# A change to a kernel

A Trainium2 kernel in Tile for eight cores. Each change is traced through the code before it is run; then its result is given, and at the end why.

## The inputs

From the reference program:

~~~python
kernel_name = 'mk_prb_d1_jaxref_r8_792660'
~~~

The reference program's inputs, by name, type and shape, before any split over the cores:

~~~text
L0_attn_resid: bfloat16 [4, 1024, 256]
L0_attn_norm_w: bfloat16 [256]
L0_attn_skip_w: bfloat16 [512, 256]
L0_attn_in_w: bfloat16 [512, 256]
L0_attn_conv_w: bfloat16 [512, 4]
L0_attn_conv_b: bfloat16 [512]
L0_attn_wd1: bfloat16 [128, 512]
L0_attn_wd2: bfloat16 [512, 128]
L0_attn_wd2_b: bfloat16 [512]
L0_attn_wB: bfloat16 [16, 512]
L0_attn_wC: bfloat16 [16, 512]
L0_attn_A_log: bfloat16 [512, 16]
L0_attn_W_D: bfloat16 [512]
L0_attn_out_w: bfloat16 [256, 512]
L0_ffn_Wr: bfloat16 [256, 8]
L0_ffn_W1: bfloat16 [8, 256, 512]
L0_ffn_V1: bfloat16 [8, 256, 512]
L0_ffn_W2: bfloat16 [8, 512, 256]
~~~

## The kernel

This version passes the check below.

~~~python
import concourse.bass as bass
import concourse.tile as tile
from concourse import mybir
from concourse.libnrt import PhysicalAddress, get_dma_mask_from_physical, logical_to_physical_core_id
F32 = mybir.dt.float32
BF16 = mybir.dt.bfloat16
U32 = mybir.dt.uint32
I32 = mybir.dt.int32
ACT = mybir.ActivationFunctionType
ALU = mybir.AluOpType
AX = mybir.AxisListType
ET = mybir.EngineType
L = 1024
D = 256
E = 512
EH = 256
N = 16
NE = 8
FF = 512
EPS = 1e-5
CHUNKS = [(0, 256), (256, 512), (768, 256)]
NCH = len(CHUNKS)
NG = 4
NB = 15
def input_shard_spec():
    return {
        "L0_attn_resid": (("core_a", "core_b"), None, None),
        "L0_attn_skip_w": ("hbm", None),
        "L0_attn_wd2": ("hbm", None),
        "L0_attn_wd2_b": ("hbm",),
        "L0_attn_A_log": ("hbm", None),
        "L0_attn_W_D": ("hbm",),
    }
def kernel(tc, ins, outs):
    from contextlib import ExitStack
    with ExitStack() as st:
        _body(tc, ins, outs, st)
def _body(tc, ins, outs, st):
    nc = tc.nc
    out = outs[0]
    x_in = ins["L0_attn_resid"]
    pid = nc.partition_id()
    j = pid % 2
    def pool(name, bufs=1):
        return st.enter_context(tc.sbuf_pool(name=name, bufs=bufs))
    def psum(name, bufs):
        return st.enter_context(tc.psum_pool(name=name, bufs=bufs))
    cp = pool("const")
    sm = pool("small", 1)
    dap = pool("dap", 10)
    hp = pool("hp", 4)
    hpp = pool("hpp", 5)
    mp = pool("moe", 3)
    slp = pool("slp", 6)
    xsp = pool("xsp", 2)
    wep = pool("wep", 4)
    cbp = pool("cbp", 5)
    dgp = pool("dgp", 10)
    dr = st.enter_context(tc.tile_pool(name="dram", bufs=1, space=bass.MemoryType.DRAM))
    ps_mm = psum("psmm", 3)
    ps_b = psum("psb", 3)
    ps_y = psum("psy", 1)
    yrecv = [cp.tile([128, 2, n // 2], BF16, name=f"yrecv{c}") for c, (t0, n) in enumerate(CHUNKS)]
    gath = [dr.tile([8, n // 2, D], BF16, name=f"gath{c}") for c, (t0, n) in enumerate(CHUNKS)]
    ident = cp.tile([128, 128], BF16, name="ident")
    zero = cp.tile([128, 512], BF16, name="zero")
    nc.vector.memset(zero[:], 0.0)
    nc.gpsimd.memset(ident[:], 1.0)
    nc.gpsimd.affine_select(out=ident[:], in_=ident[:], compare_op=ALU.is_equal, fill=0.0,
                            base=0, pattern=[[-1, 128]], channel_multiplier=1)
    cc = st.enter_context(tc.collective(
        replica_groups=[list(range(8))],
        shared_outs=[t[:] for t in yrecv] + [t[:] for t in gath],
        sems=2 * NCH))
    st.enter_context(tc.manual_schedule(engines={ET.PE, ET.Activation, ET.DVE, ET.Pool}))
    def ctile(shape, dt, name):
        return cp.tile(shape, dt, name=name)
    dma = nc.sync.dma_start
    adma = nc.scalar.dma_start
    xa = ctile([128, 8, D], BF16, "xa")
    xv = x_in[0].rearrange("(i p) d -> p i d", p=128)
    inw = ctile([128, 4, D], BF16, "inw")
    nw = ctile([128, 2], BF16, "nw")
    cw = ctile([128, 4, 4], BF16, "cw")
    alog = ctile([128, 2, N], BF16, "alog")
    cb = ctile([128, 4], BF16, "cb")
    wd1 = ctile([128, E], BF16, "wd1")
    wbc = ctile([32, E], BF16, "wbc")
    wd2 = ctile([128, 2, 128], BF16, "wd2")
    wd2b = ctile([128, 2], BF16, "wd2b")
    skw = ctile([128, 2, D], BF16, "skw")
    wD = ctile([128, 2], BF16, "wD")
    xo = ctile([128, 4, D], BF16, "xo")
    wr = ctile([128, 2, NE], BF16, "wr")
    outw = ctile([128, 2, E], BF16, "outw")
    dma(out=xa[:, 0:2, :], in_=xv[:, 0:2, :])
    adma(out=inw[:], in_=ins["L0_attn_in_w"].rearrange("(i p) d -> p i d", p=128))
    dma(out=cw[:], in_=ins["L0_attn_conv_w"].rearrange("(i p) k -> p i k", p=128))
    adma(out=alog[:], in_=ins["L0_attn_A_log"].rearrange("(i p) n -> p i n", p=128))
    dma(out=nw[:], in_=ins["L0_attn_norm_w"].rearrange("(k p) -> p k", p=128))
    dma(out=wd1[:], in_=ins["L0_attn_wd1"][:, :])
    dma(out=wbc[0:16, :], in_=ins["L0_attn_wB"][:, :])
    dma(out=wbc[16:32, :], in_=ins["L0_attn_wC"][:, :])
    dma(out=wd2[:], in_=ins["L0_attn_wd2"].rearrange("(i p) r -> p i r", p=128))
    dma(out=cb[:], in_=ins["L0_attn_conv_b"].rearrange("(i p) -> p i", p=128))
    dma(out=xa[:, 2:8, :], in_=xv[:, 2:8, :])
    dma(out=wd2b[:], in_=ins["L0_attn_wd2_b"].rearrange("(i p) -> p i", p=128))
    for c, (t0, n) in enumerate(CHUNKS):
        k = n // 256
        i0 = t0 // 256
        dma(out=xo[:, i0:i0 + k, :],
            in_=x_in[0, bass.ds(j * (n // 2) + t0, n // 2), :].rearrange("(i p) d -> p i d", p=128))
    dma(out=skw[:], in_=ins["L0_attn_skip_w"].rearrange("(i p) d -> p i d", p=128))
    dma(out=wD[:], in_=ins["L0_attn_W_D"].rearrange("(i p) -> p i", p=128))
    dma(out=wr[:], in_=ins["L0_ffn_Wr"].rearrange("(k p) e -> p k e", p=128))
    dma(out=outw[:], in_=ins["L0_attn_out_w"].rearrange("(i p) e -> p i e", p=128))
    dcw = ctile([128, 4, 4, 128], BF16, "dcw")
    def prep_dcw():
        for i in range(4):
            nc.gpsimd.affine_select(out=dcw[:, i, :, :], in_=cw[:, i, :].unsqueeze(2).to_broadcast([128, 4, 128]),
                                    compare_op=ALU.is_equal, fill=0.0, base=0, pattern=[[0, 4], [-1, 128]], channel_multiplier=1)
    irep = ctile([128, 128, NG], BF16, "irep")
    def prep_irep():
        nc.gpsimd.memset(irep[:], 1.0)
        nc.gpsimd.affine_select(out=irep[:], in_=irep[:], compare_op=ALU.is_equal, fill=0.0,
                                base=0, pattern=[[-1, 128], [0, NG]], channel_multiplier=1)
    ones = ctile([128, 128], BF16, "ones")
    nc.vector.memset(ones[:], 1.0)
    iota8 = ctile([128, 4, 8], F32, "iota8")
    thr = ctile([128, NE, 4], F32, "thr")
    iob = ctile([1, NB, NE], F32, "iob")
    tri = ctile([128, 128], BF16, "tri")
    def prep_router():
        for e in range(8):
            nc.gpsimd.memset(iota8[:, :, e:e + 1], float(e))
        for k in range(4):
            nc.gpsimd.memset(thr[:, :, k:k + 1], 128.0 * k + 0.5)
        for k in range(NB):
            nc.gpsimd.memset(iob[:, k:k + 1, :], k + 0.5)
        nc.gpsimd.memset(tri[:], 1.0)
        nc.gpsimd.affine_select(out=tri[:], in_=tri[:], compare_op=ALU.is_gt, fill=0.0,
                                base=0, pattern=[[1, 128]], channel_multiplier=-1)
    xs_d = dr.tile([NB * 128, D], BF16, name="xs_d")
    y_d = dr.tile([NB * 128, D], BF16, name="y_d")
    fill = []
    ZW = 1032
    zd = dr.tile([8, 128 * ZW], BF16, name="zd")
    def fill_zd(q):
        dma(out=zd[2 * q:2 * q + 2, :].rearrange("a f -> (a f)").rearrange("(p f) -> p f", p=128).rearrange("p (k f) -> p k f", f=344),
            in_=zero[:, 0:344].unsqueeze(1).to_broadcast([128, 6, 344]))
    def fill_xs():
        fill.append(dma(out=xs_d[:].rearrange("(b p) d -> p b d", p=128),
                        in_=zero[:, 0:D].unsqueeze(1).to_broadcast([128, NB, D])))
    xin = ctile([128, 4, 3 + L], BF16, "xin")
    nc.gpsimd.memset(xin[:, :, 0:3], 0.0)
    rot = {"k": 0, "seq": [(ps_mm, "mm")] * 3 + [(ps_y, "py1")]}
    def banks(*seq):
        rot["seq"] = list(seq)
    def bank():
        rot["k"] += 1
        return rot["seq"][rot["k"] % len(rot["seq"])]
    def mm512():
        p, tag = bank()
        return p.tile([128, 512], F32, name="mm", tag=tag)
    def mmb():
        p, tag = bank()
        return p.tile([128, 1024], BF16, name="mmb", tag=tag)
    pw = ps_y.tile([128, 512], F32, name="pw", tag="py0")
    def warm(k):
        for _ in range(k):
            nc.tensor.matmul(pw[:], lhsT=zero[:, 0:128], rhs=zero[:], start=True, stop=True)
    warm(9)
    negA = ctile([128, 2, N], F32, "negA")
    def prep_negA():
        nc.scalar.activation(negA[:], alog[:], ACT.Exp)
        nc.vector.tensor_scalar(negA[:], negA[:], -1.0, None, op0=ALU.mult)
    mva = ctile([128, 8, 2], F32, "mva")
    s12 = ctile([128, 8], F32, "s12")
    rnT = ctile([128, 2, L], BF16, "rnT")
    rn = xa
    def stats(mv, xt, i):
        stt = sm.tile([128, nc.vector.BN_STATS_DIM], F32, name=f"bnst{i % 2}")
        nc.vector.bn_stats(stt[:], xt[:, i, :])
        nc.vector.bn_aggr(mv[:, i, :], stt[:])
    def front_stats(b0, b1):
        for i in range(b0, b1):
            stats(mva, xa, i)
    mhalf = ctile([128, 8], F32, "mhalf")
    nc.gpsimd.memset(mhalf[:], -0.5)
    def rsqrt(dst, var, scale, eps):
        nc.vector.tensor_scalar(dst, var, scale, eps, op0=ALU.mult, op1=ALU.add)
        nc.gpsimd.tensor_tensor(dst, dst, mhalf[:, 0:dst.shape[1]], op=ALU.pow)
    def front_sd(b0, b1):
        rsqrt(s12[:, b0:b1], mva[:, b0:b1, 1], 1.0 + EPS, EPS * EPS)
    def front_rn(b0, b1):
        for i in range(b0, b1):
            nc.vector.tensor_scalar(rn[:, i, :], xa[:, i, :], mva[:, i, 0:1], s12[:, i:i + 1],
                                    op0=ALU.subtract, op1=ALU.mult)
    def front_ln_b(b0, b1):
        pt = mmb()
        w = (b1 - b0) * 128
        for kk in range(2):
            for i in range(b0, b1):
                o = kk * w + (i - b0) * 128
                nc.tensor.transpose(pt[:, o:o + 128], rn[:, i, kk * 128:(kk + 1) * 128], ident[:])
        src = pt[:, 0:2 * w].rearrange("p (k t) -> p k t", k=2)
        if b0 in (0, 2):
            nc.vector.tensor_copy(rnT[:, :, b0 * 128:b1 * 128], src)
        else:
            nc.scalar.copy(rnT[:, :, b0 * 128:b1 * 128], src)
    nwf = ctile([128, 2], F32, "nwf")
    cbf = ctile([128, 4], F32, "cbf")
    wd2bf = ctile([128, 2], F32, "wd2bf")
    inwT = ctile([128, 2, E], BF16, "inwT")
    skwT = ctile([128, 2, EH], BF16, "skwT")
    wd1T = ctile([128, 4, 128], BF16, "wd1T")
    wbcT = ctile([128, 4, 32], BF16, "wbcT")
    wd2T = ctile([128, EH], BF16, "wd2T")
    dwD = ctile([128, 2, 128], BF16, "dwD")
    def prep_inw():
        for kk in range(2):
            pt = mmb()
            for i in range(4):
                nc.tensor.transpose(pt[:, i * 128:(i + 1) * 128], inw[:, i, kk * 128:(kk + 1) * 128], ident[:])
            if kk == 0:
                nc.scalar.activation(inwT[:, kk, :], pt[:, 0:512], ACT.Copy, scale=nwf[:, kk:kk + 1])
            else:
                nc.vector.tensor_scalar(inwT[:, kk, :], pt[:, 0:512], nwf[:, kk:kk + 1], None, op0=ALU.mult)
    def prep_wd():
        pt = mmb()
        for i in range(4):
            nc.tensor.transpose(pt[:, i * 128:(i + 1) * 128], wd1[:, i * 128:(i + 1) * 128], ident[:])
            nc.tensor.transpose(pt[:, 512 + i * 32:512 + (i + 1) * 32], wbc[:, i * 128:(i + 1) * 128], ident[0:32, 0:32])
        nc.vector.tensor_copy(wd1T[:].rearrange("p i r -> p (i r)"), pt[:, 0:512])
        nc.vector.tensor_copy(wbcT[:].rearrange("p i r -> p (i r)"), pt[:, 512:640])
        pt = mmb()
        for i in range(2):
            nc.tensor.transpose(pt[:, i * 128:(i + 1) * 128], wd2[:, i, :], ident[:])
        nc.vector.tensor_copy(wd2T[:], pt[:, 0:256])
        nc.vector.tensor_copy(cbf[:], cb[:])
        nc.vector.tensor_copy(wd2bf[:], wd2b[:])
        nc.gpsimd.affine_select(out=dwD[:], in_=wD[:].unsqueeze(2).to_broadcast([128, 2, 128]),
                                compare_op=ALU.is_equal, fill=0.0, base=0, pattern=[[0, 2], [-1, 128]], channel_multiplier=1)
    def prep_skip():
        pt = mmb()
        for kk in range(2):
            for i in range(2):
                nc.tensor.transpose(pt[:, (2 * kk + i) * 128:(2 * kk + i + 1) * 128],
                                    skw[:, i, kk * 128:(kk + 1) * 128], ident[:])
        for kk in range(2):
            nc.scalar.activation(skwT[:, kk, :], pt[:, kk * 256:256 + kk * 256], ACT.Copy, scale=nwf[:, kk:kk + 1])
    carry = ctile([128, N, 2], F32, "carry")
    cdram = dr.tile([N, L], BF16, name="cdram")
    ctt = ctile([16, 512], BF16, "ctt")
    class Front:
        pass
    ft = {}
    def ftile(c, shape, dt, name):
        key = (name, c % 2)
        if key not in ft:
            ft[key] = pool(f"ft_{name}{c % 2}")
        return ft[key].tile(shape, dt, name=f"{name}{c % 2}")
    def front_steps(c):
        t0, n = CHUNKS[c]
        nb = n // 128
        fr = Front()
        fr.c = c
        steps = []
        evac = nc.vector.tensor_copy if c == 0 else nc.scalar.copy
        meng = nc.gpsimd if c == 2 else nc.vector
        def alloc():
            fr.xc = ftile(c, [128, 4, n], BF16, "xc")
            fr.g = ftile(c, [128, 2, n], BF16, "g")
            fr.r = ftile(c, [128, n], BF16, "r")
            fr.dl = ftile(c, [128, 2, n], F32, "dl")
            fr.ct = ctt[:, 0:n]
            fr.cbc = []
            fr.dg = []
            fr.bn = ftile(c, [128, nb, N], BF16, "bn")
            fr.u = ftile(c, [128, 2, n], BF16, "u")
            fr.uT = ftile(c, [128, nb, EH], BF16, "uT")
        def inproj(i):
            if i == 0:
                alloc()
            p = mm512()
            for kk in range(2):
                nc.tensor.matmul(p[:, 0:n], lhsT=inwT[:, kk, i * 128:(i + 1) * 128], rhs=rnT[:, kk, t0:t0 + n],
                                 start=kk == 0, stop=kk == 1)
            if c == 0 and i % 2 == 0:
                nc.vector.tensor_copy(xin[:, i, 3 + t0:3 + t0 + n], p[:, 0:n])
            else:
                nc.scalar.copy(xin[:, i, 3 + t0:3 + t0 + n], p[:, 0:n])
        def conv(i):
            p = mm512()
            for k in range(4):
                nc.tensor.matmul(p[:, 0:n], lhsT=dcw[:, i, k, :], rhs=xin[:, i, t0 + k:t0 + k + n],
                                 start=k == 0, stop=k == 3)
            nc.scalar.activation(fr.xc[:, i, :], p[:, 0:n], ACT.Silu, bias=cbf[:, i:i + 1])
        def skip(i):
            p = mm512()
            for kk in range(2):
                nc.tensor.matmul(p[:, 0:n], lhsT=skwT[:, kk, i * 128:(i + 1) * 128], rhs=rnT[:, kk, t0:t0 + n],
                                 start=kk == 0, stop=kk == 1)
            nc.scalar.activation(fr.g[:, i, :], p[:, 0:n], ACT.Silu)
        def rproj():
            p = mm512()
            for i in range(4):
                nc.tensor.matmul(p[:, 0:n], lhsT=wd1T[:, i, :], rhs=fr.xc[:, i, :], start=i == 0, stop=i == 3)
            evac(fr.r[:], p[:, 0:n])
        def cproj():
            p = mm512()
            for i in range(4):
                nc.tensor.matmul(p[0:16, 0:n], lhsT=wbcT[:, i, 16:32], rhs=fr.xc[:, i, :], start=i == 0, stop=i == 3)
            evac(fr.ct, p[0:16, 0:n])
            dma(out=cdram[:, t0:t0 + n], in_=fr.ct)
            for k in range(N // NG):
                t = cbp.tile([128, NG, n], BF16, name="cbc")
                dma(out=t[:], in_=cdram[k * NG:(k + 1) * NG, t0:t0 + n].unsqueeze(0).to_broadcast([128, NG, n]))
                fr.cbc.append(t)
        def bproj():
            fr.pbn = p = mm512()
            for b in range(nb):
                for i in range(4):
                    nc.tensor.matmul(p[:, b * 16:(b + 1) * 16], lhsT=fr.xc[:, i, b * 128:(b + 1) * 128],
                                     rhs=wbcT[:, i, 0:16], start=i == 0, stop=i == 3)
        def bevac():
            nc.vector.tensor_copy(fr.bn[:].rearrange("p b n -> p (b n)"), fr.pbn[:, 0:nb * 16])
        def delta(i):
            p = mm512()
            nc.tensor.matmul(p[:, 0:n], lhsT=wd2T[:, i * 128:(i + 1) * 128], rhs=fr.r[:], start=True, stop=True)
            nc.scalar.activation(fr.dl[:, i, :], p[:, 0:n], ACT.Softplus, bias=wd2bf[:, i:i + 1])
        def umul():
            for i in range(2):
                meng.tensor_mul(fr.u[:, i, :], fr.dl[:, i, :], fr.xc[:, bass.ds(j * 2 + i, 1), :].rearrange("p a t -> p (a t)"))
        def mkdg(k):
            if c > 0:
                if k == 0:
                    dma(out=zd[0:2 * nb, :].rearrange("q (t w) -> t q w", w=ZW)[:, :, 0:8],
                        in_=fr.bn[:].rearrange("p b (h n) -> p (b h) n", h=2))
                if k < 2:
                    ts = []
                    for b in range(nb):
                        t = dgp.tile([128, 128, 8], BF16, name="dg")
                        dma(out=t[:], in_=zd[2 * b + k, 0:128 * 1024].rearrange("(p t n) -> p t n", p=128, n=8))
                        ts.append(t)
                    fr.dg.append(ts)
                return
            t = dgp.tile([128, nb, 128, NG], BF16, name="dg")
            shp = [128, nb, 128, NG]
            nc.vector.tensor_tensor(t[:], irep[:].unsqueeze(1).to_broadcast(shp),
                                    fr.bn[:, :, k * NG:(k + 1) * NG].unsqueeze(2).to_broadcast(shp), op=ALU.mult)
            fr.dg.append(t)
        def utr():
            pt = mmb()
            for b in range(nb):
                for i in range(2):
                    nc.tensor.transpose(pt[:, b * 256 + i * 128:b * 256 + (i + 1) * 128],
                                        fr.u[:, i, b * 128:(b + 1) * 128], ident[:])
            if c == 0:
                nc.vector.tensor_copy(fr.uT[:].rearrange("p b e -> p (b e)"), pt[:, 0:nb * 256])
            else:
                nc.scalar.copy(fr.uT[:].rearrange("p b e -> p (b e)"), pt[:, 0:nb * 256])
        pre = [lambda i=i: inproj(i) for i in range(4)]
        silu = [lambda i=i: conv(i) for i in range(4)] + [lambda: skip(0), lambda: skip(1)]
        post = [rproj, lambda: delta(0), lambda: delta(1), cproj, (bproj, bevac), lambda: mkdg(0), umul, utr]
        if c == 0:
            post = [rproj, (bproj, bevac), lambda: mkdg(0), lambda: delta(0), lambda: delta(1), umul, utr, cproj]
        fr.mkdg = mkdg
        return fr, pre, silu, post
    y2s = [ctile([128, 2, 2, n // 2], BF16, f"y2_{c}") for c, (t0, n) in enumerate(CHUNKS)]
    class Scan:
        def __init__(self, fr, dve_q=()):
            self.fr = fr
            self.dve_q = dve_q
            self.das = {}
            self.next_exp = 0
            self.qs = {}
            self.pbs = {}
            self.acc_done = 0
            self.py = []
        def exps(self, upto, most=99, least=-1):
            n = CHUNKS[self.fr.c][1]
            while self.next_exp <= min(2 * upto + 1, 2 * N - 1) and (most > 0 or self.next_exp <= least):
                p, i = self.next_exp // 2, self.next_exp % 2
                if n == 512 or i == 0:
                    self.dat = dap.tile([128, 512], F32, name="da")
                da = self.dat[:] if n == 512 else self.dat[:, i * n:(i + 1) * n]
                nc.scalar.activation(da, self.fr.dl[:, i, :], ACT.Exp, scale=negA[:, i, p:p + 1])
                self.das[p, i] = da
                self.next_exp += 1
                most -= 1
        def dbx(self, k):
            if k in self.pbs or k >= 2 * N:
                return
            fr = self.fr
            n = CHUNKS[fr.c][1]
            p = k // 2
            pb = ps_b.tile([128, 512], F32, name="pb")
            for o, kk in ((0, k),) if n == 512 else ((0, 2 * p), (n, 2 * p + 1)):
                i = kk % 2
                for b in range(n // 128):
                    nc.tensor.matmul(pb[:, o + b * 128:o + (b + 1) * 128], lhsT=fr.uT[:, b, i * 128:(i + 1) * 128],
                                     rhs=fr.dg[p // NG][:, b, :, p % NG] if fr.c == 0 else fr.dg[p // 8][b][:, :, p % 8],
                                     start=True, stop=True)
                self.pbs[kk] = pb[:, o:o + n]
        def scan(self, k):
            fr = self.fr
            c = fr.c
            n = CHUNKS[c][1]
            p, i = k // 2, k % 2
            if i == 0:
                self.h = hpp.tile([128, 2, n], BF16, name="h")
            da = self.das.pop((p, i))
            nc.vector.tensor_tensor_scan(self.h[:, i, :], da, self.pbs[k],
                                         0.0 if c == 0 else carry[:, p, i:i + 1], ALU.mult, ALU.add)
            if i == 1:
                if p % NG == 1 and p // NG + 1 < N // NG:
                    fr.mkdg(p // NG + 1)
                h = self.h
                q = hp.tile([128, 2, n], BF16, name="q")
                eng = nc.vector if p in self.dve_q else nc.gpsimd
                eng.tensor_tensor(q[:], h[:], fr.cbc[p // NG][:, p % NG:p % NG + 1, :].to_broadcast([128, 2, n]), op=ALU.mult)
                if c < NCH - 1:
                    nc.gpsimd.tensor_copy(carry[:, p, :], h[:, :, n - 1])
                self.qs[p] = q
        def accum(self, upto):
            fr = self.fr
            n = CHUNKS[fr.c][1]
            xo_ = [fr.xc[:, bass.ds(j * 2 + i, 1), :].rearrange("p a t -> p (a t)") for i in range(2)]
            while self.acc_done <= min(upto, N - 1):
                p = self.acc_done
                last = p == N - 1
                if p == 0:
                    if n == 512:
                        ys = [ps_y.tile([128, 512], F32, name="py", tag=f"py{i}") for i in range(2)]
                        self.py = [y[:] for y in ys]
                        for i in range(2):
                            nc.tensor.matmul(self.py[i], lhsT=dwD[:, i, :], rhs=xo_[i], start=True, stop=False)
                    else:
                        y = ps_y.tile([128, 512], F32, name="py", tag="py0")
                        self.py = [y[:, 0:n], y[:, n:2 * n], y[:]]
                        nc.tensor.matmul(y[:], lhsT=zero[:, 0:128], rhs=zero[:], start=True, stop=False)
                        for i in range(2):
                            nc.tensor.matmul(self.py[i], lhsT=dwD[:, i, :], rhs=xo_[i], start=False, stop=False)
                q = self.qs.pop(p)
                if n == 512:
                    for i in range(2):
                        nc.tensor.matmul(self.py[i], lhsT=ident[:], rhs=q[:, i, :], start=False, stop=last)
                else:
                    nc.tensor.matmul(self.py[2], lhsT=ident[:], rhs=q[:].rearrange("p i t -> p (i t)"), start=False, stop=last)
                if last:
                    for i in range(2):
                        nc.vector.tensor_tensor(y2s[fr.c][:, :, i, :], self.py[i].rearrange("p (h t) -> p h t", h=2),
                                                fr.g[:, i, :].rearrange("p (h t) -> p h t", h=2), op=ALU.mult)
                self.acc_done += 1
    res = ctile([128, 4, D], F32, "res")
    wts = ctile([128, 2, 4], F32, "wts")
    posu = ctile([128, 4, 2], I32, "posu")
    blk = ctile([1, NB], I32, "blk")
    xn = ctile([128, 4, D], BF16, "xn")
    mvo = ctile([128, 4, 2], F32, "mvo")
    s1o = ctile([128, 4], F32, "s1o")
    onesf = ctile([128, NE], F32, "onesf")
    nc.gpsimd.memset(onesf[:], 1.0)
    def moe_ln():
        for o, k, n in ((0, 1, 1), (2, 2, 2), (6, 1, 1)):
            d = {0: 0, 2: 1, 6: 3}[o]
            nc.vector.tensor_copy(mvo[:, d:d + n, :], mva[:, bass.ds(j * k + o, n), :])
        rsqrt(s1o[:], mvo[:, :, 1], 1.0, EPS)
    xrT = inw[:].rearrange("p (k i) d -> p k (i d)", k=2)
    lg = ctile([128, 4, NE], F32, "lg")
    ex = ctile([128, 4, NE], F32, "ex")
    scattered = []
    def after(a, b):
        tc.add_manual_dep(a.ins, b.ins.name, mybir.DependencyInfo(mybir.DependencyClass.Sync, mybir.DependencyReason.DATA),
                          reason="rows written at run-time places")
    def moe_units():
        mv, s1 = mvo, s1o
        bc = [128, 4, NE]
        t_ = {k: sm.tile([128, 4, NE], F32, name=k) for k in ("lgt", "ng", "m8", "idf", "ka", "kb", "ta", "tb", "pos")}
        idx = sm.tile([128, 4, 8], U32, name="idx")
        s_ = {k: sm.tile([128, 4], F32, name=k) for k in ("a1", "b1", "mx", "sums")}
        hot = sm.tile([128, 4, NE], BF16, name="hot")
        pr = sm.tile([128, 5, NE], F32, name="pr")
        gt = sm.tile([128, NE, 4], F32, name="gt")
        nbl = sm.tile([128, NE], F32, name="nbl")
        bend = sm.tile([128, NE], F32, name="bend")
        bst = sm.tile([128, NE], F32, name="bst")
        posf = sm.tile([128, 4, 2], F32, name="posf")
        ge = sm.tile([1, NB, NE], F32, name="ge")
        blf = sm.tile([1, NB], F32, name="blf")
        pc = sm.tile([128, 5, NE], F32, name="pc")
        pp = {}
        v = nc.vector
        def tr(dst, src, eng):
            pt = mmb()
            for kk in range(2):
                for i in range(4):
                    nc.tensor.transpose(pt[:, kk * 512 + i * 128:kk * 512 + (i + 1) * 128],
                                        src[:, i, kk * 128:(kk + 1) * 128], ident[:])
            eng(dst, pt[:].rearrange("p (k t) -> p k t", k=2))
        def u_xn():
            for i in range(4):
                v.tensor_scalar(xn[:, i, :], xo[:, i, :], mv[:, i, 0:1], s1[:, i:i + 1],
                                        op0=ALU.subtract, op1=ALU.mult)
        def u_res():
            v.tensor_scalar(s_["a1"][:], s1[:], 1.0, None, op0=ALU.add)
            v.tensor_mul(s_["b1"][:], mv[:, :, 0], s1[:])
            v.tensor_scalar(s_["b1"][:], s_["b1"][:], -1.0, None, op0=ALU.mult)
        def u_res2(i):
            nc.gpsimd.tensor_scalar(res[:, i, :], xo[:, i, :], s_["a1"][:, i:i + 1], s_["b1"][:, i:i + 1],
                                    op0=ALU.mult, op1=ALU.add)
        def u_logits():
            p = mm512()
            for kk in range(2):
                nc.tensor.matmul(p[:, 32:40], lhsT=ones[:], rhs=wr[:, kk, :], start=kk == 0, stop=kk == 1)
            for i in range(4):
                for kk in range(2):
                    nc.tensor.matmul(p[:, i * 8:(i + 1) * 8], lhsT=xrT[:, kk, i * 128:(i + 1) * 128], rhs=wr[:, kk, :],
                                     start=kk == 0, stop=kk == 1)
            pp["l"] = p
        def u_logits2():
            v.tensor_copy(pc[:].rearrange("p a e -> p (a e)"), pp["l"][:, 0:40])
        def maxes():
            for i in range(4):
                v.max(t_["m8"][:, i, :], t_["ng"][:, i, :])
        def idxs():
            for i in range(4):
                v.max_index(idx[:, i, :], t_["m8"][:, i, :], t_["ng"][:, i, :])
        def onehots():
            v.tensor_tensor(t_["ka"][:], iota8[:], t_["idf"][:, :, 0:1].to_broadcast(bc), op=ALU.is_equal)
            v.tensor_tensor(t_["kb"][:], iota8[:], t_["idf"][:, :, 1:2].to_broadcast(bc), op=ALU.is_equal)
        def ranks():
            p = mm512()
            for i in range(5):
                k = min(i, 3) + (i < 4)
                for a in range(k if i < 4 else 4):
                    nc.tensor.matmul(p[:, i * 8:(i + 1) * 8], lhsT=tri[:] if a == i else ones[:], rhs=hot[:, a, :],
                                     start=a == 0, stop=a == (k if i < 4 else 4) - 1)
            pp["r"] = p
        def ranks2():
            v.tensor_copy(pr[:].rearrange("p a e -> p (a e)"), pp["r"][:, 0:40])
        def scatter(i, k):
            d = nc.gpsimd.indirect_dma_start(out=xs_d[:], out_offset=bass.IndirectOffsetOnAxis(ap=posu[:, i, k:k + 1], axis=0),
                                             in_=xn[:, i, :], in_offset=None)
            for o in scattered:
                tc.declare_no_dep(d.ins, o.ins, reason="different rows")
            after(d, fill[0])
            scattered.append(d)
        return [
            u_xn, lambda: tr(xrT, xo, nc.scalar.copy), u_logits, u_logits2,
            lambda: v.tensor_tensor(t_["lgt"][:], pc[:, 4:5, :].to_broadcast(bc), mv[:, :, 0:1].to_broadcast(bc), op=ALU.mult),
            lambda: v.tensor_sub(t_["lgt"][:], pc[:, 0:4, :], t_["lgt"][:]),
            lambda: v.tensor_tensor(lg[:], t_["lgt"][:], s1[:].unsqueeze(2).to_broadcast(bc), op=ALU.mult),
            lambda: v.reduce_max(s_["mx"][:], lg[:], axis=AX.X),
            lambda: v.tensor_sub(lg[:], lg[:], s_["mx"][:].unsqueeze(2).to_broadcast(bc)),
            lambda: nc.scalar.activation(ex[:], lg[:], ACT.Exp),
            lambda: v.tensor_scalar(t_["ng"][:], ex[:], -1.0, None, op0=ALU.mult),
            maxes, idxs,
            lambda: v.tensor_copy(t_["idf"][:], idx[:]),
            onehots,
            lambda: v.tensor_add(hot[:], t_["ka"][:], t_["kb"][:]),
            ranks, ranks2,
            lambda: v.tensor_tensor(gt[:], pr[:, 4, :].unsqueeze(2).to_broadcast([128, NE, 4]), thr[:], op=ALU.is_gt),
            lambda: v.reduce_sum(nbl[:], gt[:], axis=AX.X),
            lambda: v.tensor_tensor_scan(bend[:], onesf[:], nbl[:], 0.0, ALU.mult, ALU.add),
            lambda: v.tensor_sub(bst[:], bend[:], nbl[:]),
            lambda: v.scalar_tensor_tensor(t_["pos"][:], bst[:].unsqueeze(1).to_broadcast(bc), 128.0, pr[:, 0:4, :],
                                           op0=ALU.mult, op1=ALU.add),
            lambda: v.tensor_mul(t_["ta"][:], t_["ka"][:], t_["pos"][:]),
            lambda: v.tensor_mul(t_["tb"][:], t_["kb"][:], t_["pos"][:]),
            lambda: v.reduce_sum(posf[:, :, 0], t_["ta"][:], axis=AX.X),
            lambda: v.reduce_sum(posf[:, :, 1], t_["tb"][:], axis=AX.X),
            lambda: v.tensor_copy(posu[:], posf[:]),
            lambda: v.tensor_tensor(ge[:], iob[:], bend[0:1, :].unsqueeze(1).to_broadcast([1, NB, NE]), op=ALU.is_gt),
            lambda: v.reduce_sum(blf[:], ge[:], axis=AX.X),
            lambda: v.tensor_scalar(blk[:], blf[:], float(NE - 1), None, op0=ALU.min),
            lambda: v.tensor_mul(t_["ta"][:], t_["ka"][:], ex[:]),
            lambda: v.tensor_mul(t_["tb"][:], t_["kb"][:], ex[:]),
            lambda: v.reduce_sum(wts[:, 0, :], t_["ta"][:], axis=AX.X),
            lambda: v.reduce_sum(wts[:, 1, :], t_["tb"][:], axis=AX.X),
            lambda: v.tensor_add(s_["sums"][:], wts[:, 0, :], wts[:, 1, :]),
            lambda: v.reciprocal(s_["sums"][:], s_["sums"][:]),
            lambda: v.tensor_mul(wts[:], wts[:], s_["sums"][:].unsqueeze(1).to_broadcast([128, 2, 4])),
        ], [lambda i=i, k=k: scatter(i, k) for k in range(2) for i in range(4)], [u_res] + [lambda i=i: u_res2(i) for i in range(4)]
    xTs = {}
    yg = ctile([128, 4, 2, D], BF16, "yg")
    def gather_in(g):
        k = min(4, NB - 4 * g)
        xsb = xsp.tile([128, 4, D], BF16, name="xsb")
        def load():
            d = dma(out=xsb[:, 0:k, :], in_=xs_d[g * 512:g * 512 + k * 128, :].rearrange("(b p) d -> p b d", p=128))
            for o in scattered:
                after(d, o)
        def tr():
            pt = mmb()
            for b in range(k):
                for kk in range(2):
                    o = b * 256 + kk * 128
                    nc.tensor.transpose(pt[:, o:o + 128], xsb[:, b, kk * 128:(kk + 1) * 128], ident[:])
            xTs[g] = xsp.tile([128, 4, 2, 128], BF16, name="xT")
            nc.scalar.copy(xTs[g][:, 0:k, :, :].rearrange("p b k t -> p (b k t)"), pt[:, 0:k * 256])
        return load, tr
    class Block:
        def __init__(self, b):
            self.b = b
        def load_up(self):
            self.e = e = nc.sync.value_load(blk[0:1, self.b:self.b + 1], min_val=0, max_val=NE - 1)
            self.w1 = wep.tile([128, 2, FF], BF16, name="w1")
            dma(out=self.w1[:], in_=ins["L0_ffn_W1"][bass.ds(e, 1)].rearrange("e (k p) f -> p (e k) f", p=128))
        def load_gate(self):
            self.v1 = wep.tile([128, 2, FF], BF16, name="v1")
            dma(out=self.v1[:], in_=ins["L0_ffn_V1"][bass.ds(self.e, 1)].rearrange("e (k p) f -> p (e k) f", p=128))
        def load_down(self):
            self.w2 = wep.tile([128, 4, D], BF16, name="w2")
            dma(out=self.w2[:], in_=ins["L0_ffn_W2"][bass.ds(self.e, 1)].rearrange("e (k p) d -> p (e k) d", p=128))
        def load(self):
            self.load_up()
            self.load_gate()
            self.load_down()
        def ahead(self):
            return B[self.b + 4:self.b + 5]
        def mms(self, w):
            p = mm512()
            for f in range(4):
                for kk in range(2):
                    nc.tensor.matmul(p[:, f * 128:(f + 1) * 128], lhsT=w[:, kk, f * 128:(f + 1) * 128],
                                     rhs=xTs[self.b // 4][:, self.b % 4, kk, :], start=kk == 0, stop=kk == 1)
            return p
        def up(self):
            p = self.mms(self.w1)
            self.sl = slp.tile([128, 512], BF16, name="sl")
            nc.scalar.activation(self.sl[:], p[:], ACT.Silu)
            for n in self.ahead():
                n.load_up()
        def gate_a(self):
            self.p2 = self.mms(self.v1)
            for n in self.ahead():
                n.load_gate()
        def gate_b(self):
            self.hid = mp.tile([128, 512], BF16, name="hid")
            nc.vector.tensor_tensor(self.hid[:], self.p2[:], self.sl[:], op=ALU.mult)
        def down(self):
            b = self.b
            p = mm512()
            for f in range(4):
                nc.tensor.matmul(p[:, 0:D], lhsT=self.hid[:, f * 128:(f + 1) * 128], rhs=self.w2[:, f, :],
                                 start=f == 0, stop=f == 3)
            for n in self.ahead():
                n.load_down()
            ysb = mp.tile([128, D], BF16, name="ysb")
            nc.scalar.copy(ysb[:], p[:, 0:D])
            dma(out=y_d[b * 128:(b + 1) * 128, :], in_=ysb[:])
    def gather_out(i, k):
        nc.gpsimd.indirect_dma_start(out=yg[:, i, k, :], out_offset=None, in_=y_d[:],
                                     in_offset=bass.IndirectOffsetOnAxis(ap=posu[:, i, k:k + 1], axis=0))
    def weigh(i):
        for k in range(2):
            nc.scalar.activation(yg[:, i, k, :], yg[:, i, k, :], ACT.Copy, scale=wts[:, k, i:i + 1])
    outwT = ctile([128, 4, D], BF16, "outwT")
    def outw_prep():
        pt = mmb()
        for i in range(4):
            for dd in range(2):
                nc.tensor.transpose(pt[:, i * 256 + dd * 128:i * 256 + (dd + 1) * 128],
                                    outw[:, dd, i * 128:(i + 1) * 128], ident[:])
        nc.scalar.copy(outwT[:].rearrange("p i d -> p (i d)"), pt[:])
    fins = [ctile([128, n // 256, D], BF16, f"fin{c}") for c, (t0, n) in enumerate(CHUNKS)]
    def final(c, t):
        t0, n = CHUNKS[c]
        p = mm512()
        for k in range(2):
            nc.tensor.matmul(p[:, 0:D], lhsT=ident[:], rhs=yg[:, t0 // 256 + t, k, :], start=k == 0, stop=False)
        for i in range(2):
            nc.tensor.matmul(p[:, 0:D], lhsT=y2s[c][:, bass.ds(j, 1), i, t * 128:(t + 1) * 128].rearrange("p a t -> p (a t)"),
                             rhs=outwT[:, bass.ds(j * 2 + i, 1), :].rearrange("p a d -> p (a d)"), start=False, stop=False)
        for i in range(2):
            nc.tensor.matmul(p[:, 0:D], lhsT=yrecv[c][:, i, t * 128:(t + 1) * 128],
                             rhs=outwT[:, bass.ds(j * -2 + (2 + i), 1), :].rearrange("p a d -> p (a d)"),
                             start=False, stop=i == 1)
        nc.vector.tensor_add(fins[c][:, t, :], p[:, 0:D], res[:, t0 // 256 + t, :])
    def place(arm, r):
        base = arm.logical - arm.logical % 8
        ph = logical_to_physical_core_id(base + r, arm.node_id_4, trn_type="TRN2")
        pa = PhysicalAddress.from_phys(ph)
        return pa.pnc, arm.pa.rid, get_dma_mask_from_physical(int(arm) % 128, ph)
    def exchange_y(c):
        for arm in tc.SwitchCoreId([ET.Pool], n=256):
            me = arm.logical % 8
            pnc, rid, mask = place(arm, me ^ 1)
            cc.remote_dma(yrecv[c][:], y2s[c][:, 1 - me % 2, :, :], remote_sem=cc.sems[c], pid=pnc, routing_id=rid,
                          dma_engine_mask=mask)
    def recv_y(c):
        cc.wait_inc(cc.sems[c], 16, acquire=[yrecv[c][:]])
    def send_final(cs):
        for arm in tc.SwitchCoreId([ET.Pool, ET.SP], n=256):
            me = arm.logical % 8
            pnc, rid, mask = place(arm, 0)
            tot = sum(bin(get_dma_mask_from_physical(
                logical_to_physical_core_id(arm.logical - me + r, arm.node_id_4, trn_type="TRN2"), int(arm) % 128)).count("1")
                for r in range(8))
            for c in cs:
                cc.remote_dma(gath[c][me].rearrange("(i p) d -> p i d", p=128), fins[c][:], remote_sem=cc.sems[NCH + c], pid=pnc, routing_id=rid,
                              dma_engine_mask=mask)
            if me == 0:
                for c in cs:
                    cc.wait_inc(cc.sems[NCH + c], tot, acquire=[gath[c][:]])
                    t0, n = CHUNKS[c]
                    q = n // 128
                    dma(out=out[:, t0:t0 + n, :].rearrange("b (p q) d -> b p (q d)", q=q),
                        in_=gath[c][:].rearrange("(b r) (p q) d -> b (r p) (q d)", r=2, q=q))
    def emit(steps):
        for s in steps:
            for v in s if isinstance(s, tuple) else (s,):
                v()
    def run(sc, plan, windows, depth, cap=3, lag=3):
        at = {}
        for lo, step, units in plan:
            for k, u in enumerate(units):
                for d, v in enumerate(u if isinstance(u, tuple) else (u,)):
                    at.setdefault(min(int(lo + k * step + 1e-6) + d, 2 * N - 1), []).append(v)
        for s in range(2 * N):
            if not any(a < s < b for a, b in windows):
                sc.exps(s // 2 + depth, cap, s + 2)
            for k in range(3):
                sc.dbx(s + k)
            sc.scan(s)
            for u in at.get(s, []):
                u()
            if s % 2 == 1:
                sc.accum(s // 2 - lag)
    front_stats(0, 2)
    front_sd(0, 2)
    nc.vector.tensor_copy(nwf[:], nw[:])
    prep_dcw()
    prep_irep()
    prep_router()
    prep_negA()
    front_rn(0, 2)
    prep_inw()
    warm(8)
    front_ln_b(0, 2)
    fr0, pre, silu, post = front_steps(0)
    fr1, pre1, silu1, post1 = front_steps(1)
    mu, scat, u_res = moe_units()
    emit(pre)
    prep_wd()
    front_stats(2, 4)
    emit(silu[:4])
    emit(post)
    sc0 = Scan(fr0, (11, 13))
    sc0.exps(3)
    B = [Block(b) for b in range(NB)]
    G = [gather_in(g) for g in range(4)]
    def ups(*bs):
        return [B[b].up for b in bs]
    def gates(*bs):
        return [(B[b].gate_a, B[b].gate_b) for b in bs]
    def downs(*bs):
        return [B[b].down for b in bs]
    def loads(*bs):
        return [B[b].load for b in bs]
    sc1 = Scan(fr1, (15,))
    NP = len(mu) - 10
    run(sc0, [
        (0, 1, [lambda: (front_stats(4, 6), front_sd(2, 6)), lambda: (front_stats(6, 8), front_sd(6, 8)),
                lambda: front_rn(2, 4), lambda: (front_ln_b(2, 4), front_rn(4, 6)),
                lambda: (front_ln_b(4, 6), moe_ln(), fill_xs()), lambda: front_rn(6, 8)]),
        (6, 2, [lambda q=q: fill_zd(q) for q in range(4)]),
        (5, 1, pre1),
        (3, 1, mu[1:2]),
        (8, 1, mu[:1]),
        (8, 1, [prep_skip]),
        (5, 1, mu[2:3]),
        (6, 0.45, mu[3:NP]),
        (12, 1, silu[4:] + silu1),
        (20, 0.5, [post1[0], post1[4]]),
        (21, 0, [post1[1], post1[2]]),
        (22, 1, [post1[k] for k in (6, 7, 5, 3)]),
        (18, 1.7, scat),
        (18, 0.8, mu[NP:]),
        (28, 1, loads(0, 1, 2, 3)),
        (30, 1, [lambda: sc1.exps(1)]),
    ], [(12, 22)], 9, 4)
    fr2, pre2, silu2, post2 = front_steps(2)
    banks((ps_mm, "mm"))
    sc2 = Scan(fr2, (2, 4, 14, 15))
    run(sc1, [
        (0, 1, [G[0][0], G[1][0]]),
        (0, 1, [lambda: front_ln_b(6, 8)] + pre2),
        (4, 1, [lambda: sc0.accum(15), lambda: exchange_y(0)]),
        (5, 0.7, silu2),
        (6, 1, [G[0][1], G[2][0]]),
        (7, 1, ups(0, 1, 2, 3)),
        (10, 1, gates(0, 1, 2, 3)),
        (10, 1, post2[:1]),
        (11, 0, post2[1:3]),
        (12, 1, post2[6:] + post2[4:5]),
        (12, 1, downs(0, 1, 2, 3)),
        (12, 1, [G[1][1], G[3][0], lambda: recv_y(0)]),
        (13, 3, u_res),
        (15, 1, ups(4, 5, 6, 7, 8)),
        (16, 1, [G[2][1]]),
        (18, 1, gates(4, 5, 6, 7, 8)),
        (20, 1, downs(4, 5, 6, 7, 8)),
        (21, 1, [G[3][1]]),
        (23, 1, ups(9, 10, 11, 12, 13, 14)),
        (25, 1, gates(9, 10, 11, 12, 13, 14)),
        (27, 1, downs(9, 10, 11, 12, 13, 14)),
        (28, 1, [post2[3], post2[5]]),
        (28, 1, [lambda: sc2.exps(2), lambda: sc2.exps(4), lambda: sc2.exps(5), lambda: sc2.exps(6)]),
    ], [(4, 12), (14, 20), (22, 29)], 4)
    banks((ps_mm, "mm"), (ps_mm, "mm"), (ps_mm, "mm"), (ps_y, "py1"))
    run(sc2, [
        (1, 1, [lambda i=i, k=k: gather_out(i, k) for i in range(4) for k in range(2)]),
        (3, 1, [lambda: sc1.accum(15), lambda: exchange_y(1), outw_prep]),
        (9, 1, [lambda i=i: weigh(i) for i in range(4)]),
        (13, 1, [lambda: final(0, 0)]),
        (15, 1, [lambda: recv_y(1), lambda: final(1, 0), lambda: final(1, 1), lambda: send_final([0, 1])]),
    ], [], 9, 4)
    sc2.accum(15)
    exchange_y(2)
    recv_y(2)
    final(2, 0)
    send_final([2])
~~~

## The check

Each version is built for the chip and then run in the instruction-level simulator with its race detector on. The run must end, and the outputs must be finite and agree with the reference within bounds. A version can fail by a data race, a semaphore race, a deadlock, NaN or inf, wrong values, a read of memory that it has not written, or a refusal by the build. The simulator fills memory that was never written with NaN and refuses most reads of bytes that still belong to an earlier tile. Tile gives a tile its slot at its first write; tiles of one tag take their slots in the order in which the code first writes them, while other ready work may be reordered; a deadlock over slots is found when the kernel is built.

## Change 1, to the kernel above

~~~diff
--- before.py
+++ after.py
@@ -774,50 +774,55 @@
         (5, 1, mu[2:3]),
         (6, 0.45, mu[3:NP]),
         (12, 1, silu[4:] + silu1),
-        (20, 0.5, [post1[0], post1[4]]),
-        (21, 0, [post1[1], post1[2]]),
-        (22, 1, [post1[k] for k in (6, 7, 5, 3)]),
+        (20, 1, [post1[0], post1[4][0]]),
+        (22, 0, [post1[1], post1[2]]),
+        (23, 1, [post1[4][1], post1[5], post1[6], post1[7], post1[3]]),
         (18, 1.7, scat),
         (18, 0.8, mu[NP:]),
         (28, 1, loads(0, 1, 2, 3)),
         (30, 1, [lambda: sc1.exps(1)]),
-    ], [(12, 22)], 9, 4)
+    ], [(12, 23)], 9, 4)
     fr2, pre2, silu2, post2 = front_steps(2)
     banks((ps_mm, "mm"))
     sc2 = Scan(fr2, (2, 4, 14, 15))
     run(sc1, [
         (0, 1, [G[0][0], G[1][0]]),
         (0, 1, [lambda: front_ln_b(6, 8)] + pre2),
-        (4, 1, [lambda: sc0.accum(15), lambda: exchange_y(0)]),
-        (5, 0.7, silu2),
-        (6, 1, [G[0][1], G[2][0]]),
-        (7, 1, ups(0, 1, 2, 3)),
-        (10, 1, gates(0, 1, 2, 3)),
+        (5, 1, [lambda: sc0.accum(15), lambda: exchange_y(0)]),
+        (5, 0.8, silu2),
+        (8, 1, [G[0][1], G[2][0]]),
+        (9, 1, ups(0, 1, 2)),
         (10, 1, post2[:1]),
-        (11, 0, post2[1:3]),
-        (12, 1, post2[6:] + post2[4:5]),
-        (12, 1, downs(0, 1, 2, 3)),
-        (12, 1, [G[1][1], G[3][0], lambda: recv_y(0)]),
-        (13, 3, u_res),
-        (15, 1, ups(4, 5, 6, 7, 8)),
-        (16, 1, [G[2][1]]),
-        (18, 1, gates(4, 5, 6, 7, 8)),
-        (20, 1, downs(4, 5, 6, 7, 8)),
-        (21, 1, [G[3][1]]),
-        (23, 1, ups(9, 10, 11, 12, 13, 14)),
-        (25, 1, gates(9, 10, 11, 12, 13, 14)),
-        (27, 1, downs(9, 10, 11, 12, 13, 14)),
-        (28, 1, [post2[3], post2[5]]),
-        (28, 1, [lambda: sc2.exps(2), lambda: sc2.exps(4), lambda: sc2.exps(5), lambda: sc2.exps(6)]),
-    ], [(4, 12), (14, 20), (22, 29)], 4)
+        (12, 0, post2[1:3]),
+        (12, 1, gates(0, 1, 2)),
+        (13, 1, [lambda: recv_y(0), post2[4][0], post2[6], post2[4][1], post2[7], post2[5]]),
+        (14, 1, downs(0, 1, 2)),
+        (15, 1, [G[1][1], G[3][0]]),
+        (17, 1, ups(3, 4, 5, 6)),
+        (18, 3, u_res),
+        (19, 1, gates(3, 4, 5, 6)),
+        (21, 1, downs(3, 4, 5, 6)),
+        (23, 1, [G[2][1]]),
+        (25, 1, ups(7, 8, 9, 10)),
+        (27, 1, gates(7, 8, 9, 10)),
+        (29, 1, downs(7, 8)),
+        (28, 1, post2[3:4]),
+        (29, 1, [lambda: sc2.exps(2), lambda: sc2.exps(4), lambda: sc2.exps(6)]),
+        (31, 1, [lambda: sc2.dbx(0)]),
+    ], [(4, 13), (16, 21), (24, 30)], 4)
     banks((ps_mm, "mm"), (ps_mm, "mm"), (ps_mm, "mm"), (ps_y, "py1"))
     run(sc2, [
-        (1, 1, [lambda i=i, k=k: gather_out(i, k) for i in range(4) for k in range(2)]),
+        (0, 1, downs(9, 10)),
+        (1, 1, [G[3][1]]),
         (3, 1, [lambda: sc1.accum(15), lambda: exchange_y(1), outw_prep]),
-        (9, 1, [lambda i=i: weigh(i) for i in range(4)]),
-        (13, 1, [lambda: final(0, 0)]),
-        (15, 1, [lambda: recv_y(1), lambda: final(1, 0), lambda: final(1, 1), lambda: send_final([0, 1])]),
-    ], [], 9, 4)
+        (4, 1, ups(11, 12, 13, 14)),
+        (6, 1, gates(11, 12, 13, 14)),
+        (9, 1, downs(11, 12, 13, 14)),
+        (13, 1, [lambda i=i, k=k: gather_out(i, k) for i in range(4) for k in range(2)]),
+        (16, 1, [lambda: recv_y(1)]),
+        (20, 1, [lambda i=i: weigh(i) for i in range(4)]),
+        (24, 1, [lambda: final(0, 0), lambda: final(1, 0), lambda: final(1, 1), lambda: send_final([0, 1])]),
+    ], [(3, 8)], 9, 4)
     sc2.accum(15)
     exchange_y(2)
     recv_y(2)
~~~

### Trace

**Step 1. The hunks in order.**
- sc0 plan: `post1[0]` goes to s=20, `post1[4][0]` (bproj) to 21, both deltas to 22, bevac to 23, mkdg(0) to 24, umul to 25, utr to 26, cproj to 27. The exp window becomes (12, 23). Touches tags `mm`/`py1`, `dg`, `cbc` and `zd`.
- sc1 plan: `sc0.accum(15)` moves from 4 to 5. Blocks run as 0-2, 3-6, 7-10, with downs only through 8. bproj and bevac of chunk 2 are split. The exp windows and `sc2.exps` calls change, and `sc2.dbx(0)` is added. Touches `mm`, `pb`, `da`, `q`, `hid`, `xT`, `w1/v1/w2`.
- sc2 plan: `downs(9, 10)` at 0 and 1, `G[3][1]` at 1, blocks 11-14 from 4, gather_out from 13, recv_y(1) at 16, finals from 24, window (3, 8). Touches `mm`, `py1`, `xT`, `hid`, `yg`.

**Step 2. sc0: does splitting bproj from bevac starve PSUM?** `fr.pbn` lives from s=21 to s=23, with two deltas between. The rotation there is three `mm` entries and one `py1`. sc0 has n=256, so its accumulator is `tag="py0"` only and `py1` is free. The deltas are drained by ScalarE without needing bevac, so PE continues. bevac sits behind scan(23) on DVE, whose `pb` is written by PE at s=21, before the deltas. No cycle. mkdg(0) at 24 follows bevac, umul at 25 follows the deltas, utr at 26 follows umul.

**Step 3. sc0 exps.** `exps(3)` gives 0..7; s=0 gives 8..11, s=1 12..15, and by s=12 `upto` is 15 and index 31 is issued. The window first acts at s=13, when nothing is left. Its new end changes nothing.

**Step 4. sc1 exps: can `self.das.pop((p, i))` miss?** Indices 0..3 come from sc0. s=0 adds 4-6, s=1 7-9, s=2 10-11, s=4 12-13. The window blocks s=5..12, so scan(12) has its entry; s=13 adds 14-16 before scan(13). s=14 adds 17-19, s=15 20-22, s=16 23-25. Blocked 17..20; s=21 adds 26-28, s=22 29-31. No key is missing. At s=22 the live tiles are 22..31, ten, equal to `pool("dap", 10)`.

**Step 5. sc0.accum(15) at s=5: do `q` slots lock?** `pool("hp", 4)`: q13..q15 of sc0 are live, sc1 q0 takes the fourth at s=1, and q1 (s=3) and q2 (s=5) wait on Pool for PE to read q13 and q14. On PE, before the accum, stand dbx up to k=7, which needs scan(4) on DVE to free a `pb`. scan(4) writes an `h` in the slot of sc0's h13, whose q was already made. It needs no sc1 q1. PE reaches the accum and frees the slots. sc1's own accum first claims `py0` at s=7, after the drain at 5. chunk 2's `fr.g` is written by skip(0) at s=8, after its last chunk-0 read at 5.

**Step 6. sc1 chunk-2 chain and blocks.** convs at 5,5,6,7, skips 8,9, rproj 10, deltas 12, bproj 14, umul 15, bevac 16, utr 17, mkdg 18: each follows its source. The bproj tile may make G1's transpose at 15 wait for bevac; bevac is behind scan(16), whose `pb` was issued on PE at the start of s=14. Closed. `xT` of group 2 (s=23) reuses group 0's slot after gate_a(3) at 19; group 3 (sc2 s=1) reuses group 1's after gate_a(7) at 27. `hid` 10 at s=31 reuses 7's slot, read at 29. Weights: `ahead()` loads block b+4 in the matching stage of b, so down(9) finds w2 from down(5) at 23.

**Step 7. sc2 start: which bank does down(9) get?** After sc1 the code calls `banks((ps_mm, "mm"), (ps_mm, "mm"), (ps_mm, "mm"), (ps_y, "py1"))`. sc1 has n=512, and its accum took `tag=f"py{i}"` for i=0,1, so `py1` is its second accumulator. `ps_y = psum("psy", 1)` has one slot per tag. At s=31 of sc1, `sc.accum(s // 2 - lag)` reaches 12; products 13, 14, 15 are left for `sc1.accum(15)` at sc2 s=3. Yet down(9) (s=0), down(10) (s=1) and `G[3][1]` (s=1) now take banks before that. Whether one meets `py1` depends on `rot["k"]`, which `banks` does not reset.

**Step 8. Counting `bank()` calls.**
- Prologue: prep_inw 2, front_ln_b 1, pre 4, prep_wd 2, four convs 4, post of chunk 0 six (rproj, bproj, two deltas, utr, cproj). Total 19.
- sc0: front_ln_b 2, pre1 4, tr 1, prep_skip 1, u_logits 1, ranks 1, `silu[4:] + silu1` 8, post1 6. That is 24, total 43.
- sc1: front_ln_b 1, pre2 4, silu2 6, post2 6, G transposes 0,1,2 three, ups 0-10 eleven, gates eleven, downs 0-8 nine. That is 51, total 94.

dbx, warm and accum do not call `bank()`. down(9) raises k to 95, and 95 % 4 = 3, so `seq[3]` is `(ps_y, "py1")`. down(10) and G3 get k=96 and 97, which are `mm`.

**Step 9. Following it.** down(9)'s first matmul needs the `py1` slot. The slot is released after sc1's `self.py[1]` is last read by the DVE multiply into `y2s` under `if last:`. That multiply needs PE's matmuls for p=13..15, traced at sc2 s=3. PE is in `manual_schedule(engines={ET.PE, ...})`, so those matmuls stand behind down(9) on the same queue. down(9) waits for the release, and the release waits for PE work behind down(9). In the earlier version the first bank user in sc2 was outw_prep at s=5, after the accum at 3, so this wait could not close.

**Step 10. The remaining places.** ups(11) at s=4 follows the accum at 3. hid14 at s=10 follows down(11) at 9. gather_out starts at 13, after down(14) at 12. weigh(0..3) at 20..23 follows the last gather at 20, and finals at 24 onward follow weigh(3) and recv_y(1) at 16. `sc2.dbx(0)` needs mkdg(0) from 18 and utr from 17. None shows an earlier fault.

**Step 11. Weighing.** The one finding is the cycle over the single `py1` slot. It rests on a fixed count and fixed PE order, so it holds on every schedule and is met when the kernel is built. The forecast is a slot deadlock.

Verdict before the run: it deadlocks (chance of passing: 4 in 100).

### Result

The version deadlocked.

~~~text
concourse.bass_interp.DeadlockException: Deadlock detected!
Tile mm_2399 (needed by I-2400, InstMatmult from kernel.py::647) is waiting for a slot of tag 'py1' of pool 'psy' (bufs=1); all of that tag's slots are held by py_1537.
Tile q_2449 (needed by I-2450, InstTensorTensor from kernel.py::422) is waiting for a slot of tag 'q' (without tag= or offset=, a tile's tag is its name) of pool 'hp' (bufs=4); all of that tag's slots are held by q_2196, q_2298, q_2368, q_2413.
Tile w2_2404 (needed by I-2405, InstDMACopy from kernel.py::616) is waiting for a slot of tag 'w2' (without tag= or offset=, a tile's tag is its name) of pool 'wep' (bufs=4); all of that tag's slots are held by w2_2092, w2_2123, w2_2319, w2_2356.
If the tiles on a line above must be live at the same time, raise bufs= for their tag or give some of them another tag.
Core 0, ins I-2401, InstMatmult from kernel.py::647 deadlocked waiting for instruction I-2400, InstMatmult from kernel.py::647 to start in instruction I-2401
Core 0, ins I-2402, InstMatmult from kernel.py::647 deadlocked waiting for instruction I-2401, InstMatmult from kernel.py::647 to start in instruction I-2402
Core 0, ins I-2407, InstTensorCopy from kernel.py::652 deadlocked waiting for instruction I-2403, InstMatmult from kernel.py::647 to complete in instruction I-2407
Core 0, ins I-2408, InstDMACopy from kernel.py::653 deadlocked waiting for instruction I-2407, InstTensorCopy from kernel.py::652 to complete in instruction I-2408
Core 0, ins I-2410, InstActivation from kernel.py::388 deadlocked waiting for instruction I-2407, InstTensorCopy from kernel.py::652 to start in instruction I-2410
Core 0, ins I-2411, InstActivation from kernel.py::388 deadlocked waiting for instruction I-2410, InstActivation from kernel.py::388 to start in instruction I-2411
Core 0, ins I-2418, InstMatmult from kernel.py::647 deadlocked waiting for instruction I-2417, InstMatmu
~~~

## Trying a fix

Steps 7 to 9 found it: `mm_2399`, needed by I-2400, is `down(9)`'s tile; `py_1537` is `self.py[1]` of `sc1`. `q_2449` and `w2_2404` wait behind it. The repair keeps `py1` out of the rotation until `sc1.accum(15)` is traced.

~~~diff
--- before.py
+++ after.py
@@ -811,9 +811,9 @@
         (31, 1, [lambda: sc2.dbx(0)]),
     ], [(4, 13), (16, 21), (24, 30)], 4)
-    banks((ps_mm, "mm"), (ps_mm, "mm"), (ps_mm, "mm"), (ps_y, "py1"))
     run(sc2, [
         (0, 1, downs(9, 10)),
         (1, 1, [G[3][1]]),
-        (3, 1, [lambda: sc1.accum(15), lambda: exchange_y(1), outw_prep]),
+        (3, 1, [lambda: (sc1.accum(15), banks((ps_mm, "mm"), (ps_mm, "mm"), (ps_mm, "mm"), (ps_y, "py1"))),
+                lambda: exchange_y(1), outw_prep]),
         (4, 1, ups(11, 12, 13, 14)),
         (6, 1, gates(11, 12, 13, 14)),
~~~

`down(9)`, `down(10)` and `G[3][1]` now use the three `mm` slots, drained by ScalarE copies that need no later PE work. PE then reaches `sc1.accum(15)`, which frees `q` and `py1`; the first later `py1` user is `outw_prep` at s=5. From s=8 the `da` count stays within ten, and q4 waits only for the accumulation at s=7. The remaining risk is a fault in the later blocks or the delayed final sends that the deadlock hid. Chance of passing: 85 in 100.

The patched version passed the check.

The run confirms that the cycle over `py1` is gone and that it hid no second fault that the check sees. The patched version was not run on a chip. The patch cures the fault and leaves the instruction order as the change set it. It leaves the fourth bank out of the rotation for `down(9)`, `down(10)` and `G[3][1]` only, and the wide rotation would have placed the last two on `mm` anyway. `up(11)` at s=4 is traced after the `banks` call; it draws k=98, which is `mm`. No other place needs mending.

## Why change 1 failed

The rule is in the code: `ps_y` has one slot per tag, and PE, listed in `manual_schedule`, keeps code order. A draw of `py1` must therefore come after the matmuls that finish the accumulator holding it. Before the change, `banks(...)` widened the rotation just as early, but nothing in sc2 called `bank()` until outw_prep at s=5, after `sc1.accum(15)`; that placement protected the lines.

On a chip. The build stops while the instructions are being ordered, so no program exists and nothing reaches a chip.

The trace in hindsight. The forecast was right, by the true cause. Steps 7 to 9 decided it and hold. The recount agrees: 19 calls in the prologue, 24 in sc0, 51 in sc1, total 94, and k=95 for down(9).

One figure is false: step 2 has the `pb` of scan(23) written at s=21. Chunk 0 has n=256, so `dbx(22)` at s=20 writes the halves for 22 and 23 together, and `dbx(23)` at s=21 returns at once. The step's conclusion stands, because s=20 is also before the deltas at 22.

The result settles which draw meets `py1`: `rot["k"]` is not reset, so it is down(9). A reset to 0 would not have saved the version, because the third draw, `G[3][1]` at s=1, would then have taken `py1`, still before the accumulation. Steps 2, 5, 6 and 10 closed other suspicions. The patched version keeps those placements and passes, so none was a fault the check sees. No step rested on left-out lines.

To carry over. When work is moved across a change of the bank rotation, count the `bank()` calls up to each user that now comes after the change of rotation. Then check that the tag each one draws is not still held by an accumulator whose last matmuls come later on the same in-order PE queue.
